# A change to a kernel

A Trainium2 kernel in raw Bass. Each change is traced through the code before it is run; then its result is given, and at the end why.

## The inputs

The reference program's inputs, by name, type and shape:

~~~text
x: float32 [1250, 1024]
src: int32 [40000]
dst: int32 [40000]
edge_type_8: int32 [40000]
L0_gnn_weight: float32 [8, 1024, 1024]
L0_gnn_root: float32 [1024, 1024]
L0_gnn_bias: float32 [1024]
L0_gnn_w_gate: float32 [2048, 1024]
L0_gnn_b_gate: float32 [1024]
L0_ffn_Wr: float32 [8, 1024]
L0_ffn_br: float32 [8]
L0_ffn_W1: float32 [8, 512, 1024]
L0_ffn_b1: float32 [8, 512]
L0_ffn_W2: float32 [8, 1024, 512]
L0_ffn_b2: float32 [8, 1024]
L0_ffn_gamma: float32 [1024]
L0_ffn_beta: float32 [1024]
~~~

## The kernel

This version passes the check below. Parts that the changes do not touch are left out, as marked.

~~~python
import itertools
from contextlib import ExitStack
import concourse.bass as bass
import concourse.mybir as mybir
from concourse.bass import IndirectOffsetOnAxis
F32 = mybir.dt.float32
F32R = mybir.dt.float32r
F16 = mybir.dt.float16
I32 = mybir.dt.int32
ALU = mybir.AluOpType
ACT = mybir.ActivationFunctionType
AX = mybir.AxisListType
P = 128
N, D, R, E, F = 1250, 1024, 8, 8, 512
HALF = 512
TILES = -(-N // P)
KD = D // P
KF = F // P
EDGES, EP = 40000, P
EC = -(-EDGES // EP)
PAD_DST = P * 4096
GROUP = 4
GROUPS = (EDGES + TILES * (GROUP * P - 1)) // (GROUP * P)
BLOCKS = GROUPS * GROUP
BLOCK_T = P
BLOCKS_T = (2 * N + E * (BLOCK_T - 1)) // BLOCK_T
TILES_T = BLOCKS_T
HALVES_E = 2 * E
RING = 4
B2_AT = (0, 32, 64)
B2_K = 72
BUCKETS = TILES * R
CHUNKS_R, CH_ROOT, CH_GATEX, CH_GATEU, CH_EXP = 2 * R, 2 * R, 2 * R + 2, 2 * R + 4, 2 * R + 6
CW = KD * HALF
PIECE = 1024
# ... lines 36 to 46 stand in the diff
PASSES = BLOCKS // SLOTS
UNITS = 4 * TILES
def rows(m):
    return min(P, N - m * P)
def program(nc, x, src, dst, etype, wchunks, bias, b_gate, wr, br, b1, b2, gamma, beta, out):
    ctx = ExitStack()
    with ctx:
        def sb(name, shape, dt=F32):
            return ctx.enter_context(nc.sbuf_tensor(name, shape, dt))
        def sem(name):
            return ctx.enter_context(nc.semaphore(name))
        y_dram = nc.dram_tensor("y_rows", (R * N, D), F32, kind="Internal").ap()
        zx_dram = nc.dram_tensor("zx_rows", (N, D), F32, kind="Internal").ap()
        x1_dram = nc.dram_tensor("x1_rows", (N, D), F32, kind="Internal").ap()
        t_dram = nc.dram_tensor("t_rows", (N, D), F32, kind="Internal").ap()
        o_dram = nc.dram_tensor("o_rows", (TILES_T * P, D), F32, kind="Internal").ap()
        sorted_dram = nc.dram_tensor("sorted_rows", (BLOCKS * P, 3), F32, kind="Internal").ap()
        we_dram = nc.dram_tensor("split_experts", (HALVES_E * P, 2 * CW), F32, kind="Internal").ap()
        local_dram = nc.dram_tensor("local_rows", (3 * P, P), F16, kind="Internal").ap()
        w_raw = sb("w_raw", [P, 2, PIECE])
        acc = sb("acc", [P, TILES, D])
        ident = sb("ident", [P, P])
        mean_all = sb("mean_all", [P, TILES])
        rstd_all = sb("rstd_all", [P, TILES])
        router = sb("router", [P, TILES, E])
        b1_sb = sb("b1_sb", [P, E, KF])
        wr_raw = sb("wr_raw", [P, KD, E])
        wr_hi = sb("wr_hi", [P, KD, E], F32R)
        wr_lo = sb("wr_lo", [P, KD, E], F32R)
        br_bc = sb("br_bc", [P, E])
        stats = sb("stats", [P, 2, 2, 6])
        aggr = sb("aggr", [P, 2, 2])
        rs = sb("rs", [P, 2, 4])
        b1_here = sb("b1_here", [P, 2, KF])
        weights = ctx.enter_context(ExitStack())
        w_hi = weights.enter_context(nc.sbuf_tensor("w_hi", [P, 2, CW], F32R))
        w_lo = weights.enter_context(nc.sbuf_tensor("w_lo", [P, 2, CW], F32R))
        sorting = ctx.enter_context(ExitStack())
        def sort_sb(name, shape, dt=F32):
            return sorting.enter_context(nc.sbuf_tensor(name, shape, dt))
        sort_row = sort_sb("sort_row", [P, BLOCKS], I32)
        sort_local = sort_sb("sort_local", [P, BLOCKS])
        sort_recip = sort_sb("sort_recip", [P, BLOCKS])
        group_tile = sort_sb("group_tile", [P, GROUPS], I32)
        gate_word = sort_sb("gate_word", [1, 2])
        operands = ctx.enter_context(ExitStack())
        xnT_hi = operands.enter_context(nc.sbuf_tensor("xnT_hi", [P, KD, N], F32R))
        xnT_lo = operands.enter_context(nc.sbuf_tensor("xnT_lo", [P, KD, N], F32R))
        products = ctx.enter_context(ExitStack())
        work = products.enter_context(nc.sbuf_tensor("work", [P, 4096], F32))
        psum = ctx.enter_context(nc.psum_tensor("psum", [P, 8, HALF], F32))
        bank = [psum[:, i, :] for i in range(8)]
        w_ready_hi, w_ready_lo = sem("w_ready_hi"), sem("w_ready_lo")
        w_loaded = [sem("w_loaded0"), sem("w_loaded1")]
        landed = [sem(f"landed{i}") for i in range(SLOTS)]
        PLACED = [16 * len(range(i, EC, IN_FLIGHT)) for i in range(IN_FLIGHT)]
# ... lines 103 to 106 left out
        def wait_after_first(eng, semaphore, count):
            if not isinstance(count, int) or count > 0:
                eng.wait_ge(semaphore, count)
# ... lines 110 to 163 left out
        with ExitStack() as stage:
# ... lines 165 to 205 left out
            def _(v):
                link = chained(v)
                def lo_parts(m):
                    for q in range(2):
                        v.wait_ge(hi_done, 2 * m + q + 1)
                        src_t = four(4 + 2 * (m % 2) + q, rows(m))
                        cols = slice(m * P, m * P + rows(m))
                        v.tensor_tensor(xnT_lo[:, 4 * q:4 * q + 4, cols], src_t,
                                        xnT_hi[:, 4 * q:4 * q + 4, cols].bitcast(F32), ALU.subtract)\
# ... lines 215 to 236 left out
                def hi_parts(m):
                    act.wait_ge(t_done, m + 1)
                    for q in range(2):
                        src_t = four(4 + 2 * (m % 2) + q, rows(m))
                        act.activation(xnT_hi[:, 4 * q:4 * q + 4, m * P:m * P + rows(m)], src_t, ACT.Copy)\
                            .then_inc(hi_done, 1)
                def evac(m):
                    act.wait_ge(mm_done, m + 1)
                    if m >= 4:
                        act.wait_ge(y_stored[m % 4], 16 * (m // 4))
                    act.activation(stage_y[:rows(m), m % 4, :], bank[m % 4][:rows(m), :], ACT.Copy)\
                        .then_inc(evac_done, 1)
                for m in range(TILES):
                    a, rm = m % 2, rows(m)
                    act.wait_ge(var_ready, m + 1)
                    act.activation(rs[:rm, a, 1:2], rs[:rm, a, 0:1], ACT.Sqrt).then_inc(std_ready, 1)
                    if m < 2:
                        for q in (2 * m, 2 * m + 1):
                            hi_piece(act, 0, 0, q)
                    if m >= 1:
                        hi_parts(m - 1)
                    if m in (2, 4, 6, 8):
                        hi_piece(act, 1, 1, m // 2 - 1)
                    if m >= 3:
                        evac(m - 3)
                hi_parts(TILES - 1)
                for m in range(TILES - 3, TILES):
                    evac(m)
            @block.tensor
            def _(pe):
                def products(m):
                    pe.wait_ge(lo_done, 2 * (m + 1))
                    if m == 0:
                        pe.wait_ge(w_ready_hi, PIECES)
                        pe.wait_ge(w_ready_lo, PIECES)
                    if m >= 4:
                        pe.wait_ge(evac_done, m - 3)
                    tile_products(pe, 0, m, bank[m % 4])
                pe.wait_ge(id1, 1)
                for m in range(TILES):
                    pe.wait_ge(xn_ready, m + 1)
                    if m >= 2:
                        pe.wait_ge(lo_done, 2 * (m - 1))
                    rm = rows(m)
                    for k in range(KD):
                        t = transpose(pe, bank[4 + 2 * (m % 2) + k // 4][:, (k % 4) * P:(k % 4) * P + rm],
                                      xn[:rm, m % 4, k * P:(k + 1) * P], rm)
                    t.then_inc(t_done, 1)
                    if m >= 1:
                        products(m - 1)
                products(TILES - 1)
        EARLY = 4
        index = acc[:, :, :].rearrange("p t d -> p (t d)")
        used = [0]
        def carve(words, dt=F32):
            at = used[0]
            used[0] += words
            assert used[0] <= TILES * D
            ap = index[:, at:at + words]
            return ap if dt == F32 else ap.bitcast(dt)
        e_dest = carve(EC, I32)
        e_rec = carve(3 * EC).rearrange("p (c w) -> p c w", w=3)
        e_bucket, e_count = carve(EC), carve(LOOKS * LOOK)
        two_f, part_f = carve(2 * BUCKETS), carve(1)
        counts_h = carve(BUCKETS, F16)
        local_t = carve(3 * P // 2, F16).rearrange("p (g n) -> p g n", g=3)
        first_reused = used[0]
# ... lines 304 to 321 stand in the diff
        x_raw = carve(2 * PIECE).rearrange("p (s n) -> p s n", s=2)
        x_hi, x_lo = carve(PIECE, F32R), carve(PIECE, F32R)
        X_PIECES = HALVES_E * PIECES
        X_AT = [(c, m) for c in range(EARLY, RELATION_CHUNKS - 1) for m in range(TILES)
                if m % 2 == 0 or m == TILES - 1 and c >= EARLY + 2]
        EXPERT_PIECE = {at: p for p, at in enumerate(X_AT[:X_PIECES])}
        PREFIX_BANK, LOCAL_BANK, COUNT_BANK = bank[6], bank[5], bank[7]
        gather_first = 2
        with ExitStack() as stage:
            def ssem(name):
                return stage.enter_context(nc.semaphore(name))
            edges_in, iota_done, edges_ready = ssem("p_edges"), ssem("p_iota"), ssem("p_eready")
            tri_done, totals_done, prefix_done = ssem("p_tri"), ssem("p_totals"), ssem("p_prefix")
            pads_made, pads_stored, dest_ready = ssem("p_pads"), ssem("p_padst"), ssem("p_dest")
            hot_ready, hot_used = ssem("p_hot"), ssem("p_hotused")
            local_turned, local_copied, local_stored = ssem("p_lturn"), ssem("p_lcopy"), ssem("p_lst")
            spread_in = [ssem("p_spread0"), ssem("p_spread1")]
            counts_ready, spread_hot, look_done, look_read = (
                ssem("p_counts"), ssem("p_spreadhot"), ssem("p_look"), ssem("p_lookread"))
            recs_ready, bias_in = ssem("p_recs"), ssem("p_bias")
            sorted_in, pool_ch, sorted_out = ssem("p_sorted"), ssem("p_poolch"), ssem("p_sortedout")
            x_in = [ssem("x_in0"), ssem("x_in1")]
            x_hi_done, x_lo_done = ssem("x_hi"), ssem("x_lo")
            x_hi_stored, x_lo_stored = ssem("x_hist"), ssem("x_lost")
# ... lines 346 to 356 stand in the diff
            @block.sync
            def _(sp):
                for ap, of in ((e_src, src), (e_dst, dst), (e_type, etype)):
                    sp.dma_start(ap, of).then_inc(edges_in, 16)
                sp.wait_ge(pads_made, 1)
                sp.dma_start(sorted_dram.rearrange("(p j) w -> p j w", p=P), l_rec).then_inc(pads_stored, 16)
                def load_spread(n):
                    if n == 0:
                        sp.wait_ge(local_copied, 3)
                        sp.dma_start(local_dram.rearrange("(g c) n -> c g n", g=3), local_t).then_inc(local_stored, 16)
                        sp.wait_ge(local_stored, 16)
                        sp.wait_ge(pads_stored, 16)
                    if n >= 2:
                        sp.wait_ge(look_done, n - 1)
                    cols = look_cols(n)
                    of = local_dram[cols.start:cols.stop, :].rearrange("c n -> (c n)").unsqueeze(0)
                    sp.dma_start(spread[:, n % 2, 0:len(cols) * P], of.to_broadcast([P, len(cols) * P]))\
                        .then_inc(spread_in[n % 2], 16)
                def load_expert_piece(p):
                    h, q = p // PIECES, p % PIECES
                    sp.dma_start(x_raw[:, p % 2, :], wchunks[(CH_EXP + h) * P:(CH_EXP + h + 1) * P, q * PIECE:(q + 1) * PIECE])\
                        .then_inc(x_in[p % 2], 16)
                def store_expert_piece(p):
                    h, q = p // PIECES, p % PIECES
                    for k, (of, made, stored) in enumerate(((x_hi, x_hi_done, x_hi_stored), (x_lo, x_lo_done, x_lo_stored))):
                        sp.wait_ge(made, p + 1)
                        sp.dma_start(we_dram[h * P:(h + 1) * P, k * CW + q * PIECE:k * CW + (q + 1) * PIECE],
                                     of.bitcast(F32)).then_inc(stored, 16)
                def chunk(r, c, s):
                    for m in range(TILES):
                        t = TILES * s + m
                        p = EXPERT_PIECE.get((c, m))
                        if p == 0:
                            sp.wait_ge(counts_ready, 1)
                            load_expert_piece(0)
                        if p is not None and p >= 1:
                            store_expert_piece(p - 1)
                        if p is not None and p + 1 < X_PIECES:
                            load_expert_piece(p + 1)
# ... lines 396 to 402 stand in the diff
                        sp.dma_start(y_dram[bass.ds(r * N + m * P, rows(m)), s * HALF:(s + 1) * HALF],
                                     stage_y[:rows(m), t % 4, :]).then_inc(y_stored[t % 4], 16)
                        if m in (1, 3, 5, 7):
                            q = (m - 1) // 2 + 2
                            raw_free(sp, 4 * (c + 1) + q)
                            load_piece(sp, c + 1 + q // 4, q % 4)
                chunk(0, 1, 1)
                for r in range(1, R):
                    for s in range(2):
                        chunk(r, 2 * r + s, s)
                sp.wait_ge(sorted_out, 1)
                sp.wait_ge(x_hi_stored, 16 * X_PIECES)
                sp.wait_ge(x_lo_stored, 16 * X_PIECES)
                for m in range(TILES):
                    sp.dma_start(acc[:, m, :], bias[0:1, :].to_broadcast([P, D])).then_inc(bias_in, 16)
                sp.wait_ge(bias_in, 16 * TILES)
                for i in range(4):
                    sp.wait_ge(y_stored[i], 16 * 5 * R)
            @block.scalar
            def _(act):
                def chunk(c, s):
                    for m in range(TILES):
                        t = TILES * s + m
                        act.wait_ge(mm_done, c * TILES + m + 1)
                        act.wait_ge(y_stored[t % 4], 16 * 5 * (c // 2) + 16 * (t // 4))
                        act.activation(stage_y[:rows(m), t % 4, :], bank[t % 4][:rows(m), :], ACT.Copy)\
                            .then_inc(evac_done, 1)
                        if m in (1, 3, 5, 7):
                            hi_piece(act, c + 1, 1 - s, (m - 1) // 2)
                        p = EXPERT_PIECE.get((c, m))
                        if p is not None:
                            act.wait_ge(x_in[p % 2], 16 * (p // 2 + 1))
                            if p >= 1:
                                act.wait_ge(x_hi_stored, 16 * p)
                                act.wait_ge(x_lo_done, p)
                            act.activation(x_hi, x_raw[:, p % 2, :], ACT.Copy).then_inc(x_hi_done, 1)
                for c in range(1, RELATION_CHUNKS):
                    chunk(c, c % 2)
            @block.tensor
            def _(pe):
                def prefix():
                    pe.wait_ge(totals_done, 1)
                    pe.wait_ge(tri_done, 1)
                    pe.matmul(PREFIX_BANK[:, 0:TILES], tri, e_totals, start=True, stop=True)
                    pe.matmul(PREFIX_BANK[:, TILES:2 * TILES], ones, e_totals, start=True, stop=True)\
                        .then_inc(prefix_done, 1)
                def turn_local():
                    pe.wait_ge(edges_ready, 1)
                    for g in range(3):
                        w = min(P, EC - g * P)
                        transpose(pe, LOCAL_BANK[:w, g * P:(g + 1) * P], e_loc[:, g * P:g * P + w])\
                            .then_inc(local_turned, 1)
                def counts(n):
                    pe.wait_ge(hot_ready, n + 1)
# ... lines 457 to 472 stand in the diff
                def chunk(c, s):
                    pe.wait_ge(w_ready_hi, 4 * c + 4)
                    pe.wait_ge(w_ready_lo, 4 * c + 4)
                    for m in range(TILES):
                        pe.wait_ge(evac_done, c * TILES + m - 3)
                        tile_products(pe, s, m, bank[(TILES * s + m) % 4])
                        if isinstance(c, int):
# ... lines 480 to 489 stand in the diff
                with pe.Fori(EARLY, R) as r:
                    for s in range(2):
                        chunk(2 * r + s, s)
            @block.vector
            def _(v):
                link = chained(v)
                v.memset(local_t, 0.0)
                v.memset(l_rec[:, :, 0].bitcast(I32), Y_PAD)
                v.memset(l_rec[:, :, 1:3], 0.0).then_inc(pads_made, 1)
                v.wait_ge(edges_in, 48)
                v.tensor_copy(e_srcf, e_src)
                v.tensor_copy(e_typef, e_type)
                v.memset(e_ones, 1.0)
                v.tensor_scalar(e_loc_i, e_dst, P - 1, None, ALU.bitwise_and)
                link(v.tensor_scalar(e_tile_i, e_dst, P.bit_length() - 1, None, ALU.logical_shift_right))
                v.tensor_copy(e_loc, e_loc_i)
                link(v.tensor_copy(e_tile, e_tile_i))
                link(v.scalar_tensor_tensor(out=e_bucket, in0=e_tile, scalar=float(R), in1=e_typef,
                                            op0=ALU.mult, op1=ALU.add))
                v.wait_ge(iota_done, 3)
                v.tensor_copy(lane_f, lane_i)
                v.tensor_copy(part_f, part_i)
                v.tensor_copy(group_f, group_i)
                for h in range(2):
                    i = v.tensor_copy(two_f[:, h * BUCKETS:(h + 1) * BUCKETS], lane_i[:, 0:BUCKETS])
                link(i)
                v.memset(e_scan, 0.0).then_inc(edges_ready, 1)
                link(v.tensor_scalar(e_pos, e_tile, float(TILES), float(1 << 20), ALU.is_ge, ALU.mult))
                link(v.tensor_scalar(e_pos, e_pos, -1.0, None, ALU.add))
                for t in range(TILES):
                    i = v.tensor_scalar(e_mask, e_tile, float(t), 0.0, ALU.is_equal, ALU.add,
                                        accum_out=e_totals[:, t:t + 1])
# ... lines 522 to 535 stand in the diff
                    v.wait_ge(local_turned, 3)
                    for g in range(3):
                        w = min(P, EC - g * P)
                        v.tensor_copy(local_t[:w, g, :], LOCAL_BANK[:w, g * P:(g + 1) * P]).then_inc(local_copied, 1)
                def table():
                    v.wait_ge(hot_used, BATCHES)
                    link(v.tensor_copy(count_i, COUNT_BANK[:, 0:BUCKETS]))
                    v.tensor_scalar(count_hi, count_i, 0xFFFF00, None, ALU.bitwise_and)
                    link(v.tensor_scalar(count_i, count_i, 0xFF, None, ALU.bitwise_and))
                    v.tensor_copy(counts_h[:, 0:BUCKETS], count_i)
                    v.tensor_copy(counts_h[:, BUCKETS:2 * BUCKETS], count_hi).then_inc(counts_ready, 1)
                def starts():
                    v.wait_ge(prefix_done, 1)
                    v.tensor_copy(t_off, PREFIX_BANK[:, 0:TILES])
                    link(v.tensor_copy(t_count, PREFIX_BANK[:, TILES:2 * TILES]))
                    link(v.tensor_scalar(t_count, t_count, float(GROUP * P - 1), None, ALU.add))
                    link(v.tensor_copy(t_int, t_count))
                    link(v.tensor_scalar(t_int, t_int, (GROUP * P).bit_length() - 1, None, ALU.logical_shift_right))
                    link(v.tensor_copy(t_groups, t_int))
                    link(v.memset(t_start, 0.0))
                    for t in range(1, TILES):
                        link(v.tensor_tensor(t_start[:, t:t + 1], t_start[:, t - 1:t], t_groups[:, t - 1:t], ALU.add))
                    link(v.scalar_tensor_tensor(out=t_off, in0=t_start, scalar=float(GROUP * P), in1=t_off,
                                                op0=ALU.mult, op1=ALU.add))
                    link(v.memset(l_tile, 0.0))
                    for t in range(1, TILES):
                        link(v.scalar_tensor_tensor(out=l_tile, in0=group_f, scalar=t_start[:, t:t + 1], in1=l_tile,
                                                    op0=ALU.is_ge, op1=ALU.add))
                    link(v.tensor_copy(group_tile[:, :], l_tile))
                def positions(first, last):
                    for t in range(first, last):
                        link(v.tensor_scalar(e_mask, e_tile, float(t), None, ALU.is_equal))
                        link(v.tensor_tensor_scan(e_scan, e_ones, e_mask, 0.0, ALU.mult, ALU.add))
                        link(v.scalar_tensor_tensor(out=e_scan, in0=e_scan, scalar=t_off[:, t:t + 1], in1=e_mask,
                                                    op0=ALU.add, op1=ALU.mult))
                        link(v.tensor_tensor(e_pos, e_pos, e_scan, ALU.add))
                def records():
                    link(v.tensor_copy(e_tile_i, e_pos))
                    v.tensor_scalar(e_loc_i, e_tile_i, P - 1, None, ALU.bitwise_and)
                    link(v.tensor_scalar(e_tile_i, e_tile_i, P.bit_length() - 1, None, ALU.logical_shift_right))
                    v.tensor_copy(e_scan, e_loc_i)
                    link(v.tensor_copy(e_pos, e_tile_i))
                    link(v.scalar_tensor_tensor(out=e_scan, in0=e_scan, scalar=float(BLOCKS), in1=e_pos,
                                                op0=ALU.mult, op1=ALU.add))
                    v.tensor_copy(e_dest, e_scan)
                    link(v.scalar_tensor_tensor(out=e_srcf, in0=e_typef, scalar=float(N), in1=e_srcf,
                                                op0=ALU.mult, op1=ALU.add))
                    v.tensor_copy(e_rec[:, :, 0].bitcast(I32), e_srcf)
                    v.tensor_copy(e_rec[:, :, 1], e_loc).then_inc(dest_ready, 1)
                def compare(n):
                    w = len(look_cols(n)) * P
                    v.wait_ge(spread_in[n % 2], 16 * (n // 2 + 1))
                    at = spread[:, n % 2, 0:w]
                    v.tensor_scalar(at, at, part_f[:, 0:1], None, ALU.is_equal).then_inc(spread_hot, 1)
                def read(n):
                    v.wait_ge(look_done, n + 1)
                    cols = look_cols(n)
                    for q, col in enumerate(cols):
# ... lines 594 to 601 stand in the diff
                def sort_out():
                    v.wait_ge(sorted_in, 16)
                    v.tensor_copy(sort_row[:, :], l_rec[:, :, 0].bitcast(I32))
                    v.tensor_copy(sort_local[:, :], l_rec[:, :, 1])
                    link(v.tensor_copy(sort_recip[:, :], l_rec[:, :, 2]))
                    v.tensor_copy(sort_local[:, 0:1], l_rec[:, 0:1, 1]).then_inc(sorted_out, 1)
# ... lines 608 to 614 stand in the diff
                            for n in hist_batches(c, m):
# ... lines 616 to 628 stand in the diff
                        if p is not None:
                            if p >= 1:
                                v.wait_ge(x_lo_stored, 16 * p)
                            v.wait_ge(x_hi_done, p + 1)
                            v.tensor_tensor(x_lo, x_raw[:, p % 2, :], x_hi.bitcast(F32), ALU.subtract).then_inc(x_lo_done, 1)
                        if (c, m) == (RELATION_CHUNKS - 1, TILES - 1):
                            sort_out()
                for c in range(1, RELATION_CHUNKS):
                    chunk(c, c % 2)
            @block.gpsimd
            def _(pool):
                pool.memset(tri, 1.0).then_inc(pool_ch, 1)
                pool.memset(ones, 1.0).then_inc(pool_ch, 1)
                pool.memset(gate_word[:, :], 0.0).then_inc(pool_ch, 1)
                pool.iota(lane_i, pattern=[[1, P]], base=0, channel_multiplier=0).then_inc(iota_done, 1)
                pool.iota(part_i, pattern=[[0, 1]], base=0, channel_multiplier=1).then_inc(iota_done, 1)
                pool.iota(group_i, pattern=[[1, GROUPS]], base=0, channel_multiplier=0).then_inc(iota_done, 1)
                pool.wait_ge(pool_ch, 3)
                pool.affine_select(out=tri, in_=tri, compare_op=ALU.is_gt, fill=0.0, base=0,
                                   pattern=[[1, P]], channel_multiplier=-1).then_inc(tri_done, 1)
                pool.wait_ge(pads_stored, 16)
                pool.wait_ge(dest_ready, 1)
                for c in range(EC):
                    if c % IN_FLIGHT == 0:
                        if c > 0:
                            for i in range(IN_FLIGHT):
                                pool.wait_ge(landed[i], 16 * (c // IN_FLIGHT))
                        pool.wait_ge(recs_ready, min(EC - 1, c + IN_FLIGHT - 1) // LOOK + 1)
                        pool.tensor_tensor(gate_word[:, 1:2], gate_word[:, 0:1], gate_word[:, 0:1], ALU.add)\
                            .then_inc(pool_ch, 1)
                        pool.wait_ge(pool_ch, 4 + c // IN_FLIGHT)
                    pool.indirect_dma_start(sorted_dram, IndirectOffsetOnAxis(ap=e_dest[:, c:c + 1], axis=0),
                                            e_rec[:, c, :], None, bounds_check=BLOCKS * P - 1, oob_is_err=False)\
                        .then_inc(landed[c % IN_FLIGHT], 16)
                for i in range(IN_FLIGHT):
                    pool.wait_ge(landed[i], PLACED[i])
                pool.dma_start(l_rec, sorted_dram.rearrange("(p j) w -> p j w", p=P)).then_inc(sorted_in, 16)
        products.close()
        def slot_of(b):
            return (w_hi if b < SLOTS // 2 else w_lo)[:, 1, b % (SLOTS // 2) * D:(b % (SLOTS // 2) + 1) * D]
        def direct(j):
            return j % SLOTS == SLOTS - 1
        SPLIT_NO = list(itertools.accumulate((not direct(j) for j in range(BLOCKS)), initial=0))
        DIRECT_NO = list(itertools.accumulate((direct(j) for j in range(BLOCKS)), initial=0))
        SPLIT_AT = [j for j in range(BLOCKS) if not direct(j)]
        DIRECT_AT = [j for j in range(BLOCKS) if direct(j)]
        UNIT_AT = {-1: 0}
        for u in range(1, UNITS):
            UNIT_AT[u - 1 + u // TILES] = u
        PIECES_AT = {TILES - 1: RELATION_CHUNKS + 1, 2 * TILES: RELATION_CHUNKS + 2, 3 * TILES + 1: RELATION_CHUNKS + 3,
                     4 * TILES + 2: CH_GATEU}
        def pieces_in(i):
            return [(PIECES_AT[i], q) for q in range(PIECES)] if i in PIECES_AT else []
# ... lines 682 to 695 left out
        with ExitStack() as stage:
# ... lines 697 to 700 left out
            y_hi = ssb("y_hi", [P, 2, D], F32R)
            hot = ssb("hot", [P, 2, GROUP, P], F32R)
            hot_scaled = ssb("hot_scaled", [P, 2, P])
            lanes, lanes_i = ssb("lanes", [P, P]), ssb("lanes_i", [P, P], I32)
# ... lines 705 to 764 left out
            def _(v):
# ... lines 766 to 777 left out
                for i in range(PASSES):
                    pieces = pieces_in(i)
                    for h in range(2):
# ... lines 781 to 784 left out
                        v.tensor_tensor(hot[:, h, 0:splits, :], lanes[:, :].unsqueeze(1).to_broadcast([P, splits, P]),
                                        sort_local[:, GROUP * g:GROUP * g + splits].unsqueeze(2).to_broadcast([P, splits, P]),
# ... lines 787 to 862 left out
        with ExitStack() as stage:
# ... lines 864 to 867 left out
            x_s = ssb("x_s", [P, 2, D])
            z_s = ssb("z_s", [P, 2, D])
# ... lines 870 to 892 left out
            def _(sp):
# ... lines 894 to 898 left out
                sp.dma_start(br_bc[:, :], br[0:1, :].to_broadcast([P, E])).then_inc(wr_in, 16)
# ... lines 900 to 911 left out
            def _(act):
                def hi(m, done, out_sem, b):
                    act.wait_ge(done, m + 1)
# ... lines 915 to 947 left out
            def _(pool):
                for s in range(TILES):
                    a, rm = s % 2, rows(s)
                    pool.wait_ge(zx_in[a], 16 * (s // 2 + 1))
                    pool.dma_start(z_s[:rm, a, :], b_gate[0:1, :].to_broadcast([rm, D]), accum_op=ALU.add)\
                        .then_inc(zx_shifted[a], 16)
            @block.tensor
            def _(pe):
                def transposed(m, b, done):
# ... lines 957 to 959 left out
                    t.then_inc(done, 1)
# ... lines 961 to 1010 left out
            def _(v):
                link = chained(v)
                link(v.memset(router[:, :, :], 0.0))
                def lo(m, hi_sem, out_sem, b):
                    for q in range(2):
                        v.wait_ge(hi_sem, 2 * m + q + 1)
                        cols = slice(m * P, m * P + rows(m))
                        v.tensor_tensor(opT_lo[:, 4 * q:4 * q + 4, cols], four(b + q, rows(m)),
                                        opT_hi[:, 4 * q:4 * q + 4, cols].bitcast(F32), ALU.subtract)\
# ... lines 1020 to 1063 left out
        place_i = route_sb("place_i", [P, COLS], I32)
        token_at = route_sb("token_at", [P, TILES_T], I32)
        expert_of = route_sb("expert_of", [P, BLOCKS_T], I32)
        par_of, need_of = route_sb("par_of", [P, BLOCKS_T], I32), route_sb("need_of", [P, BLOCKS_T], I32)
        end_of, row_of = route_sb("end_of", [P, E], I32), route_sb("row_of", [P, E], I32)
        route_w = route_sb("route_w", [P, TILES, B2_K])
        t_s = route_sb("t_s", [P, 2, D])
# ... lines 1071 to 1076 left out
        with ExitStack() as stage:
# ... lines 1078 to 1082 left out
            lane_i, lane_f = ssb("lane_i", [P, P], I32), ssb("lane_f", [P, P])
            before_i, before = ssb("before_i", [P, E, E], I32), ssb("before", [P, E, E])
            token_i, token_f = ssb("token_i", [P, TILES], I32), ssb("token_f", [P, TILES])
# ... lines 1086 to 1091 left out
            blocks_f, blocks_i = ssb("blocks_f", [P, E]), ssb("blocks_i", [P, E], I32)
            block_end, start = ssb("block_end", [P, E]), ssb("start", [P, E])
            place = ssb("place", [P, COLS])
            low_i, high_i = ssb("low_i", [P, COLS], I32), ssb("high_i", [P, COLS], I32)
            low_f, high_f = ssb("low_f", [P, COLS]), ssb("high_f", [P, COLS])
            hot_low = ssb("hot_low", [P, COLS, P], F16)
            hot_high, hot_token = ssb("hot_high", [P, COLS, TILES_T]), ssb("hot_token", [P, COLS, TILES_T], F16)
            listed, empty = ssb("listed", [P, TILES_T]), ssb("empty", [P, TILES_T])
            past = ssb("past", [P, BLOCKS_T, E - 1])
            used, last, turn = ssb("used", [P, E]), ssb("last", [P, E]), ssb("turn", [P, E])
            match, by_end, turn_i = ssb("match", [P, E, E]), ssb("by_end", [P, E, E]), ssb("turn_i", [P, BLOCKS_T], I32)
# ... lines 1103 to 1106 left out
            def _(pool):
                pool.memset(r_tri[:, :], 1.0).then_inc(made, 1)
                pool.memset(r_ones[:, :], 1.0).then_inc(made, 1)
                pool.iota(lane_i[:, :], pattern=[[1, P]], base=0, channel_multiplier=0).then_inc(made, 1)
# ... lines 1111 to 1138 left out
            def _(v):
# ... lines 1140 to 1142 left out
                link(v.tensor_tensor(lg, lg, br_bc[:, :].unsqueeze(1).to_broadcast([P, TILES, E]), ALU.add))
                v.reduce_max(top[:, :], lg, axis=AX.X)
                mine, other = lg.unsqueeze(3).to_broadcast(four_d), lg.unsqueeze(2).to_broadcast(four_d)
# ... lines 1146 to 1151 left out
                link(v.tensor_copy(lane_f[:, :], lane_i[:, :]))
                link(v.tensor_scalar(before[:, :, :], before[:, :, :], 0.0, None, ALU.is_lt))
                link(v.tensor_tensor(same[:, :, :, :], same[:, :, :, :],
                                     before[:, :, :].unsqueeze(1).to_broadcast(four_d), ALU.mult))
# ... lines 1156 to 1184 left out
                link(v.tensor_tensor(past[:, :, :], lane_f[:, 0:BLOCKS_T].unsqueeze(2).to_broadcast([P, BLOCKS_T, E - 1]),
                                     start[:, 1:E].unsqueeze(1).to_broadcast([P, BLOCKS_T, E - 1]), ALU.is_ge))
# ... lines 1187 to 1189 left out
                link(v.scalar_tensor_tensor(out=prefix[:, :, :], in0=start[:, :].unsqueeze(1).to_broadcast([P, COLS, E]),
# ... lines 1191 to 1198 left out
                v.tensor_tensor(hot_low[:, :, :], lane_f[:, :].unsqueeze(1).to_broadcast([P, COLS, P]),
                                low_f[:, :].unsqueeze(2).to_broadcast([P, COLS, P]), ALU.is_equal)
                link(v.tensor_tensor(hot_high[:, :, :], lane_f[:, 0:TILES_T].unsqueeze(1).to_broadcast([P, COLS, TILES_T]),
                                     high_f[:, :].unsqueeze(2).to_broadcast([P, COLS, TILES_T]), ALU.is_equal))
                for k in range(2):
                    at = slice(k * TILES, (k + 1) * TILES)
                    i = v.tensor_tensor(hot_token[:, at, :], hot_high[:, at, :],
                                        token_f[:, :].unsqueeze(2).to_broadcast([P, TILES, TILES_T]), ALU.mult)
                i.then_inc(hot_ready, 1)
                v.tensor_scalar(used[:, :], blocks_f[:, :], 1.0, None, ALU.min)
                link(v.tensor_scalar(last[:, :], block_end[:, :], block_end[:, E - 1:E], float(BLOCKS_T), ALU.is_ge, ALU.mult))
                link(v.memset(used[:, 0:2], 1.0))
                v.tensor_tensor(last[:, :], last[:, :], block_end[:, :], ALU.max)
                v.tensor_tensor(past[:, :, :], past[:, :, :], used[:, 0:E - 1].unsqueeze(1).to_broadcast([P, BLOCKS_T, E - 1]),
                                ALU.mult)
                link(v.tensor_tensor_scan(turn[:, :], ones_c[:, 0:E], used[:, :], 0.0, ALU.mult, ALU.add))
                link(v.tensor_tensor(turn[:, :], turn[:, :], used[:, :], ALU.subtract))
                v.reduce_sum(listed[:, 0:BLOCKS_T], past[:, :, :], axis=AX.X)
                link(v.tensor_tensor(match[:, :, :], lane_f[:, 0:E].unsqueeze(2).to_broadcast([P, E, E]),
                                     turn[:, :].unsqueeze(1).to_broadcast([P, E, E]), ALU.is_equal))
                v.tensor_scalar(last[:, :], last[:, :], float(-BLOCKS_T), None, ALU.add)
                link(v.tensor_tensor(match[:, :, :], match[:, :, :], used[:, :].unsqueeze(1).to_broadcast([P, E, E]), ALU.mult))
                v.tensor_copy(turn_i[:, :], listed[:, 0:BLOCKS_T])
                v.tensor_scalar(need_of[:, :], listed[:, 0:BLOCKS_T], 1.0, None, ALU.add)
                v.tensor_tensor(by_end[:, :, :], match[:, :, :], last[:, :].unsqueeze(1).to_broadcast([P, E, E]), ALU.mult)
                link(v.tensor_tensor(match[:, :, :], match[:, :, :], lane_f[:, 0:E].unsqueeze(1).to_broadcast([P, E, E]), ALU.mult))
# ... lines 1225 to 1230 left out
                for k in range(2):
                    of = chosen[:, k * TILES:(k + 1) * TILES, :]
                    i = v.tensor_tensor(of, of, weight_of[:, k, :].unsqueeze(2).to_broadcast([P, TILES, E]), ALU.mult)
# ... lines 1234 to 1246 left out
        with ExitStack() as stage:
# ... lines 1248 to 1254 left out
            o_s = ssb("o_s", [P, D])
            b2_s = ssb("b2_s", [B2_K, D], F32R)
# ... lines 1257 to 1268 left out
            def _(sp):
# ... lines 1270 to 1272 left out
                sp.dma_start(gamma_bc, gamma[0:1, :].to_broadcast([P, D])).then_inc(const_in, 16)
                for n in range(HALVES_E):
                    if n >= RING:
                        done = s2_done if n % 2 else s1_done
# ... lines 1277 to 1280 left out
                        sp.wait_ge(done, end)
# ... lines 1282 to 1286 left out
            def _(pool):
# ... lines 1288 to 1296 left out
                for m in range(TILES):
                    pool.dma_start(x1_dram[m * P:m * P + rows(m), :], beta[0:1, :].to_broadcast([rows(m), D]),
# ... lines 1299 to 1304 left out
            def _(act):
# ... lines 1306 to 1311 left out
                def output(b):
# ... lines 1313 to 1319 left out
                    act.activation(o_s[:, HALF:D], bank[1], ACT.Copy).then_inc(o_read, 1)
# ... lines 1321 to 1390 left out
            def _(pe):
# ... lines 1392 to 1410 left out
                def second(b, par, need):
# ... lines 1412 to 1415 left out
                    for q in range(2):
                        n = 0
                        for x_, k2 in ((hT_hi, 0), (hT_hi, 1), (hT_lo, 0)):
                            for k in range(KF):
                                at = k * D + q * HALF
# ... lines 1421 to 1464 left out
        with ExitStack() as stage:
# ... lines 1466 to 1470 left out
            o_in = ssb("o_in", [P, SL, 2, D])
            x1_s = ssb("x1_s", [P, TILES, D])
# ... lines 1473 to 1540 left out
_OUTS = [((N, D), "float32")]
def kernel(**inputs):
# ... lines 1543 to 1547 left out
    def edges(name, fill):
        e = np.full(EP * EC, fill, np.int32)
        e[:EDGES] = a(name)
        return e.reshape(EP, EC)
# ... lines 1552 to 1559 left out
    chunks += halves(root) + halves(gate[D:]) + halves(gate[:D])
    for e in range(E):
        chunks.append(w1[e].T.reshape(KD, P, F).transpose(1, 0, 2).reshape(P, -1))
        chunks.append(w2[e].T.reshape(KF, P, D).transpose(1, 0, 2).reshape(P, -1))
    arrays = {
# ... lines 1565 to 1567 left out
        "bias": a("L0_gnn_bias").reshape(1, D), "b_gate": a("L0_gnn_b_gate").reshape(1, D),
# ... lines 1569 to 1572 left out
        "gamma": a("L0_ffn_gamma").reshape(1, D), "beta": a("L0_ffn_beta").reshape(1, D),
# ... lines 1574 to 1583 left out
~~~

## The check

Each version is built for the chip and then run in the instruction-level simulator with its race detector on. The run must end, and the outputs must be finite and agree with the reference within bounds. A version can fail by a data race, a semaphore race, a deadlock, NaN or inf, wrong values, a read of memory that it has not written, or a refusal by the build. The simulator fills memory that was never written with NaN and refuses most reads of bytes that still belong to an earlier tile. The race detector takes semaphore waits and drains, with what follows from them, as order. Queue order serves between TensorE's matmuls and transposes, except in the row-tile case below; on another engine it does not order a compute instruction's write after an earlier compute instruction's read, whatever the distance. It also counts as data races, when nothing orders them, two engines on one PSUM bank and 32-partition quadrant, reads included; two matmuls from different row tiles of one tiling mode into one bank and quadrant; and two Pool instructions in which different Q7 cores both read or both write the same 16 partitions, the cores being counted from each operand's start partition. A wait on an engine's compute instruction covers its earlier compute instructions. Most reads of SBUF or PSUM bytes last written under another tensor's name are refused, padding included.

## Change 1, to the kernel above

~~~diff
--- before.py
+++ after.py
@@ -36,11 +36,12 @@
 PIECES = CW // PIECE
 EPS = 1e-5
 Y_PAD = 1 << 20
-HOT_BATCH = 4
+HOT_BATCH, HOT_SLOTS = 4, 8
 BATCHES = -(-EC // HOT_BATCH)
 BATCHES_PER_TILE = 3
 LOOK = 12
 LOOKS = -(-EC // LOOK)
+HIST_STEP = 2
 HIST_CHUNK, LOOK_CHUNK, RELATION_CHUNKS = 1, 4, 2 * R
 IN_FLIGHT = 8
 SLOTS = 8
@@ -304,18 +305,16 @@
         e_src, e_dst, e_type = (carve(EC, I32) for _ in range(3))
         e_loc_i, e_tile_i = (carve(EC, I32) for _ in range(2))
         e_srcf, e_typef, e_loc, e_tile = (carve(EC) for _ in range(4))
-        e_mask, e_scan, e_pos, e_ones = (carve(EC) for _ in range(4))
+        e_pos, e_ones = carve(EC), carve(EC)
+        e_mask, e_scan = e_src.bitcast(F32), e_type.bitcast(F32)
         e_totals, t_count, t_groups, t_start, t_off = (carve(TILES) for _ in range(5))
         t_int = carve(TILES, I32)
         group_i, group_f, l_tile = carve(GROUPS, I32), carve(GROUPS), carve(GROUPS)
-        lane_i, lane_f, part_i, part_f = carve(P, I32), carve(P), carve(1, I32), carve(1)
-        two_f = carve(2 * BUCKETS)
+        lane_i, lane_f, part_i = carve(P, I32), carve(P), carve(1, I32)
         tri, ones = carve(P), carve(P)
-        hot_bucket = carve(4 * HOT_BATCH * BUCKETS // 2, F16).rearrange("p (s b n) -> p s b n", s=4, b=HOT_BATCH)
-        hot_local = carve(4 * HOT_BATCH * P // 2, F16).rearrange("p (s b n) -> p s b n", s=4, b=HOT_BATCH)
-        local_t = carve(3 * P // 2, F16).rearrange("p (g n) -> p g n", g=3)
+        hot_bucket = carve(HOT_SLOTS * HOT_BATCH * BUCKETS // 2, F16).rearrange("p (s b n) -> p s b n", s=HOT_SLOTS, b=HOT_BATCH)
+        hot_local = carve(HOT_SLOTS * HOT_BATCH * P // 2, F16).rearrange("p (s b n) -> p s b n", s=HOT_SLOTS, b=HOT_BATCH)
         count_i, count_hi = carve(BUCKETS, I32), carve(BUCKETS, I32)
-        counts_h = carve(BUCKETS, F16)
         spread = work[:, 2048:2048 + 2 * LOOK * P // 2].bitcast(F16).rearrange("p (s n) -> p s n", s=2)
         l_rec = work[:, 2048:2048 + 3 * BLOCKS].rearrange("p (j w) -> p j w", w=3)
         used[0] = first_reused
@@ -346,11 +345,11 @@
             block = stage.enter_context(nc.Block())
             def step_of(c, m):
                 return (c - HIST_CHUNK) * TILES + m
-            def hist_batches(c, m):
-                n = BATCHES_PER_TILE * (step_of(c, m) - 1)
+            def hist_batches(c, m, late=0):
+                n = BATCHES_PER_TILE * (step_of(c, m) - HIST_STEP - late)
                 return range(max(0, n), max(0, min(BATCHES, n + BATCHES_PER_TILE)))
-            def look_batch(c, m):
-                n = (c - LOOK_CHUNK) * TILES + m
+            def look_batch(c, m, late=0):
+                n = (c - LOOK_CHUNK) * TILES + m - late
                 return n if 0 <= n < LOOKS else None
             def look_cols(n):
                 return range(n * LOOK, min(EC, (n + 1) * LOOK))
@@ -396,7 +395,7 @@
                         if p == X_PIECES - 1:
                             store_expert_piece(p)
                         if isinstance(c, int):
-                            ahead = look_batch(c + (m + 2) // TILES, (m + 2) % TILES)
+                            ahead = look_batch(c, m, -1)
                             if ahead is not None:
                                 load_spread(ahead)
                         sp.wait_ge(evac_done, c * TILES + m + 1)
@@ -457,16 +456,17 @@
                     for q in range(HOT_BATCH):
                         col = n * HOT_BATCH + q
                         if col < EC:
-                            i = pe.matmul(COUNT_BANK[:, 0:BUCKETS], hot_local[:, n % 4, q, :], hot_bucket[:, n % 4, q, :],
+                            i = pe.matmul(COUNT_BANK[:, 0:BUCKETS], hot_local[:, n % HOT_SLOTS, q, :], hot_bucket[:, n % HOT_SLOTS, q, :],
                                           start=(col == 0), stop=(col == EC - 1))
                     i.then_inc(hot_used, 1)
                 def looks(n):
                     pe.wait_ge(spread_hot, n + 1)
-                    wait_after_first(pe, look_read, n)
                     if n == 0:
                         pe.wait_ge(counts_ready, 1)
                         pe.wait_ge(local_copied, 3)
                     for q in range(len(look_cols(n))):
+                        if n >= 1 and q % (LOOK // 2) == 0:
+                            pe.wait_ge(look_read, 2 * n - 1 + q // (LOOK // 2))
                         i = pe.matmul(bank[4 + q // 3][:, q % 3 * 2 * BUCKETS:(q % 3 + 1) * 2 * BUCKETS],
                                       spread[:, n % 2, q * P:(q + 1) * P], counts_h, start=True, stop=True)
                     i.then_inc(look_done, 1)
@@ -480,10 +480,10 @@
                             if (c, m) == (HIST_CHUNK, 3):
                                 prefix()
                                 turn_local()
-                            for n in hist_batches(c, m):
+                            for n in hist_batches(c, m, 1):
                                 counts(n)
-                            if look_batch(c, m) is not None:
-                                looks(look_batch(c, m))
+                            if look_batch(c, m, 1) is not None:
+                                looks(look_batch(c, m, 1))
                 chunk(1, 1)
                 for c in range(2, 2 * EARLY):
                     chunk(c, c % 2)
@@ -522,14 +522,14 @@
                     link(i)
                 v.memset(e_scan, 0.0).then_inc(totals_done, 1)
                 def hots(n):
-                    if n >= 4:
-                        v.wait_ge(hot_used, n - 3)
+                    if n >= HOT_SLOTS:
+                        v.wait_ge(hot_used, n - HOT_SLOTS + 1)
                     cols = slice(n * HOT_BATCH, min(EC, (n + 1) * HOT_BATCH))
                     b = cols.stop - cols.start
-                    v.tensor_tensor(hot_bucket[:, n % 4, 0:b, :],
+                    v.tensor_tensor(hot_bucket[:, n % HOT_SLOTS, 0:b, :],
                                     lane_f[:, 0:BUCKETS].unsqueeze(1).to_broadcast([P, b, BUCKETS]),
                                     e_bucket[:, cols].unsqueeze(2).to_broadcast([P, b, BUCKETS]), ALU.is_equal)
-                    v.tensor_tensor(hot_local[:, n % 4, 0:b, :], lane_f.unsqueeze(1).to_broadcast([P, b, P]),
+                    v.tensor_tensor(hot_local[:, n % HOT_SLOTS, 0:b, :], lane_f.unsqueeze(1).to_broadcast([P, b, P]),
                                     e_loc[:, cols].unsqueeze(2).to_broadcast([P, b, P]), ALU.is_equal)\
                         .then_inc(hot_ready, 1)
                 def turned():
@@ -594,8 +594,9 @@
                         at = bank[4 + q // 3][:, q % 3 * 2 * BUCKETS:(q % 3 + 1) * 2 * BUCKETS]
                         i = v.scalar_tensor_tensor(out=at, in0=two_f, scalar=e_bucket[:, col:col + 1], in1=at,
                                                    op0=ALU.is_equal, op1=ALU.mult, accum_out=e_count[:, col:col + 1])
-                    i.then_inc(look_read, 1)
-                    v.wait_ge(look_read, n + 1)
+                        if q == LOOK // 2 - 1 or q == len(cols) - 1:
+                            i.then_inc(look_read, 1 if len(cols) > LOOK // 2 else 2)
+                    v.wait_ge(look_read, 2 * n + 2)
                     at = slice(cols.start, cols.stop)
                     link(v.tensor_scalar(e_count[:, at], e_count[:, at], 1.0, None, ALU.max))
                     v.reciprocal(e_rec[:, at, 2], e_count[:, at]).then_inc(recs_ready, 1)
@@ -608,7 +609,7 @@
                 side = {(HIST_CHUNK, 3): [turned], (HIST_CHUNK, 5): [starts],
                         (HIST_CHUNK + 1, 2): [lambda: positions(0, 3)], (HIST_CHUNK + 1, 6): [lambda: positions(3, 6)],
                         (HIST_CHUNK + 2, 0): [lambda: positions(6, 8)], (HIST_CHUNK + 2, 2): [lambda: positions(8, TILES)],
-                        (HIST_CHUNK + 2, 4): [records], (HIST_CHUNK + 2, 8): [table]}
+                        (HIST_CHUNK + 2, 4): [records], (LOOK_CHUNK, 0): [table]}
                 def chunk(c, s):
                     for m in range(TILES):
                         if isinstance(c, int):
@@ -616,13 +617,11 @@
                                 hots(n)
                             for of in side.get((c, m), ()):
                                 of()
-                            k = look_batch(c, m)
+                            k, done = look_batch(c, m), look_batch(c, m, 2)
+                            if done is not None:
+                                read(done)
                             if k is not None:
                                 compare(k)
-                            if k is not None and k >= 1:
-                                read(k - 1)
-                            if k == LOOKS - 1:
-                                read(k)
                         if m in (1, 3, 5, 7):
                             lo_piece(v, c + 1, 1 - s, (m - 1) // 2)
                         p = EXPERT_PIECE.get((c, m))
~~~

### Trace

1. Hunks in order.
 - Constants: HOT_SLOTS = 8 and HIST_STEP = 2.
 - Carving: e_mask and e_scan become views of e_src and e_type. The late copies of part_f, two_f, local_t and counts_h go. hot_bucket and hot_local get 8 slots.
 - hist_batches and look_batch gain `late`.
 - Sync: `ahead` is one step instead of two.
 - PE counts(): slot index modulo 8. looks(): waits on look_read by halves.
 - PE chunk: counts and looks run one step late.
 - Vector hots(): waits and slots modulo 8. read(): look_read rises twice per batch. table moves to (4,0). read runs two steps after compare and precedes it in the step.

2. Space. EC = 313, BUCKETS = 80, TILES = 10, GROUPS = 45110 // 512 = 88, LOOKS = 27, BATCHES = 79. Words before first_reused: 313 + 939 + 313 + 324 + 160 + 1 + 80 + 192 = 2322. After it: 939 + 626 + 1252 + 626 + 50 + 10 + 264 + 257 + 256 = 4280, then hot_bucket 8·4·80/2 = 1280, hot_local 8·4·128/2 = 2048, counts 160. The total is 2322 + 7768 = 10090, and `assert used[0] <= TILES * D` allows 10240. It fits.

3. Do the removed names still exist? `two_f, part_f = carve(2 * BUCKETS), carve(1)`, `counts_h = carve(BUCKETS, F16)` and `local_t` stand above first_reused; the removed lines only redefined them. counts_h has 80 words, so 160 F16, which covers `counts_h[:, BUCKETS:2 * BUCKETS]`. Writers precede readers: `v.tensor_copy(part_f, part_i)`, the two_f copies, `v.memset(local_t, 0.0)`, table. These now lie outside the x_raw area, so expert pieces cannot overwrite counts_h while looks run.

4. Does the alias of e_scan on e_type, and e_mask on e_src, break a read? The sources are read by `v.tensor_copy(e_srcf, e_src)` and `v.tensor_copy(e_typef, e_type)`. Vector queue order alone would not order the later write. But `link(v.tensor_scalar(e_tile_i, ...))` and further links follow before `v.memset(e_scan, 0.0).then_inc(edges_ready, 1)`, and a wait on an instruction covers earlier ones. The e_mask writes come later still. The DMA writes of both were waited for by `v.wait_ge(edges_in, 48)`. All printed later reads use e_srcf and e_typef. The tensor name is acc throughout. The body of chained is left out; its use as a wait is what the name and every call imply.

5. Expert buffers: x_raw, x_hi and x_lo cover 4096 words from first_reused, overlapping e_src to part_i and the start of tri. Are those dead? Sync waits `counts_ready` before piece 0 at (4,0). table follows every hots (lane_f), starts and records on the vector engine, and tri's PE read is behind prefix_done. hot_bucket starts at 4280, past the area. Closed.

6. Histogram trips. hots: n = 3·(step − 2): steps 0 and 1 give range(0, 0), step 2 gives 0..2, step 28 = (3,8) gives 78 alone. counts: steps 3 to 29, so (3,9) handles 78, col 312 being `stop`. table at (4,0) waits hot_used 79, reached by PE at (3,9), which needs only hots of (3,8). Slots: hots(8) waits hot_used 1, meaning counts(0), the last reader of slot 0. In step 4 the vector engine needs counts(0) from PE step 3. PE at (1,3) first runs prefix and turn_local, on vector work done before the chunks and, for prefix, also on GpSimd's tri_done; starts and turned do not precede what PE needs. No cycle.

7. Look trips. The base step is (4,0). compare(n) runs at step n, looks(n) at n+1, read(n) at n+2. The last are compare(26) at (6,6), looks at (6,7), read at (6,8); PE unrolls c up to 7. Sync loads n at step n−1, load 0 at (3,9), where (3−4)·10+9+1 = 0.

8. Can a cycle form? At step 5: sync load_spread(6) waits look_done 5, from looks(4) on PE step 5. looks(4) waits spread_hot 5 (vector step 4) and look_read 7 and 8, from read(3) at vector step 5. read(3) waits look_done 4, PE step 4. read precedes compare(5), whose load was issued at sync step 4 and needed looks(3), PE step 4. PE's tile products precede looks in the step, so scalar evacuation is not held by looks. Expert waits on vector and scalar at a step need sync's store at the top of that step, ahead of load_spread. Each dependency goes to an earlier step or an earlier place in the same one. With the order compare-before-read the chain would be tighter; here it closes.

9. Bank ordering. read(n) uses banks 4..7, three columns each. Increments follow q = 5 and q = 11, so values are 2n+1 and 2n+2. looks(n) waits 2n−1 at q = 0 and 2n at q = 6. The first half uses banks 4 and 5, the second 6 and 7, so PE may write 4 and 5 while the vector engine still works on 6 and 7: different banks, which the Trainium skill's PSUM page measures as clean. read(n) itself waits for the whole looks(n) through look_done n+1. At looks(0), bank 7's count data was read before counts_ready, bank 5's before local_copied 3, bank 6's in the linked starts, which precedes table.

10. The last batch has 313 − 312 = 1 column: q = 0 is `len(cols) - 1`, and it increments by 2, to 54 = 2·26+2. Only the vector engine raises look_read, so no foreign increment can meet a wait. Is an increment of 2 legal? The Trainium skill's overview says compute semaphores increment by 1. No printed line shows the builder rejecting another amount, and then_inc takes a value. This stays a small open risk for the build.

11. Spread slots: load n waits look_done n−1, so PE finished slot n%2 of n−2, after compare n−2 through spread_hot. l_rec shares these bytes; sync waits pads_stored before load 0, and the final pool load follows recs_ready 27, hence looks(26). e_count after the last half is covered by `v.wait_ge(look_read, 2 * n + 2)`.

12. Weighing: no race, cycle or overlap was found. The riskiest new access is PE overwriting banks 4 and 5 during the second half of read, closed by `pe.wait_ge(look_read, 2 * n - 1 + q // (LOOK // 2))`. The alias of e_scan on e_type is closed by the links before it. The only residue is the increment of 2. The forecast is a pass.

Verdict before the run: it passes the check (chance of passing: 86 in 100).

### Result

The version passed the check.

## Why change 1 passed

A near version failed with a data race:

~~~text
RaceCondition: Single-core race (core 0)
WRITE(acc) without proper synchronization with prior op READ(acc) which is DVE instruction #425, but this WRITE is only synchronized with DVE instructions through #424.
Prior Instruction I-6164 : DVE TensorScalarPtr wait:S[p_spread0]>=16 out=[dt.float16@work_set+4096:[[8192, 128], [1, 1536]]] in=[dt.float16@work_set+4096:[[8192, 128], [1, 1536]], dt.float32@acc_set+6346:[[10240, 128], [1, 1]]] op0=AluOpType.is_equal reverse0=False op1=AluOpType.bypass reverse1=False apply_transpose=False is_tensor_scalar_addr=False is_scalar_tensor_tensor=False is_tensor_tensor_scan=False negate_second_output=False  update:S[p_spreadhot]++1
[cut]
~~~

From that version to this one:

~~~diff
--- before.py
+++ after.py
@@ -37,5 +37,5 @@
 EPS = 1e-5
 Y_PAD = 1 << 20
-HOT_BATCH, HOT_SLOTS = 4, 6
+HOT_BATCH, HOT_SLOTS = 4, 8
 BATCHES = -(-EC // HOT_BATCH)
 BATCHES_PER_TILE = 3
@@ -293,5 +293,5 @@
             at = used[0]
             used[0] += words
-            print("USED", used[0], words)
+            assert used[0] <= TILES * D
             ap = index[:, at:at + words]
             return ap if dt == F32 else ap.bitcast(dt)
@@ -311,12 +311,9 @@
         t_int = carve(TILES, I32)
         group_i, group_f, l_tile = carve(GROUPS, I32), carve(GROUPS), carve(GROUPS)
-        lane_i, lane_f, part_i, part_f = carve(P, I32), carve(P), carve(1, I32), carve(1)
-        two_f = carve(2 * BUCKETS)
+        lane_i, lane_f, part_i = carve(P, I32), carve(P), carve(1, I32)
         tri, ones = carve(P), carve(P)
         hot_bucket = carve(HOT_SLOTS * HOT_BATCH * BUCKETS // 2, F16).rearrange("p (s b n) -> p s b n", s=HOT_SLOTS, b=HOT_BATCH)
         hot_local = carve(HOT_SLOTS * HOT_BATCH * P // 2, F16).rearrange("p (s b n) -> p s b n", s=HOT_SLOTS, b=HOT_BATCH)
-        local_t = carve(3 * P // 2, F16).rearrange("p (g n) -> p g n", g=3)
         count_i, count_hi = carve(BUCKETS, I32), carve(BUCKETS, I32)
-        counts_h = carve(BUCKETS, F16)
         spread = work[:, 2048:2048 + 2 * LOOK * P // 2].bitcast(F16).rearrange("p (s n) -> p s n", s=2)
         l_rec = work[:, 2048:2048 + 3 * BLOCKS].rearrange("p (j w) -> p j w", w=3)
~~~

The risk is the overlay: `used[0] = first_reused` lets `x_raw`, `x_hi` and `x_lo` take 4096 words over the early tables. Folding `e_mask` and `e_scan` into other tables moves everything carved after them 626 words nearer.

In the near version the removed line `lane_i, lane_f, part_i, part_f = carve(P, I32), carve(P), carve(1, I32), carve(1)` put `part_f` at word 2322 + 4024 = 6346, the message's `acc_set+6346`. `x_lo` covers words 5394 to 6417. The prior read is `compare`, whose scalar is `part_f`; the write is likely the `x_lo` subtract, since the message does not name it. `compare` runs from (4, 0) to (6, 6), while expert pieces start at (4, 0). Their chain starts from `sp.wait_ge(counts_ready, 1)`, which covers vector work through `table` but not later compares. The message states the rule: the write was synchronized only through #424, and the read is #425.

Here `two_f, part_f = carve(2 * BUCKETS), carve(1)` stands before `first_reused`, so both lie outside the overlay. What still lies under it is last read before `counts_ready`. In the earlier passing kernel the 626 words of `e_mask` and `e_scan` put the late `part_f` at 2322 + 4650 = 6972, beyond the overlay.

On a chip. No chip run of this version is shown, and a pass in the simulator leaves that open.

The trace in hindsight. The forecast was right. Steps 3 and 5 decided it together: `two_f`, `part_f` and `counts_h` sit below `first_reused`, and the tables under the expert buffers are dead once `counts_ready` is met. Step 3 names `counts_h` as the table spared; the near run reports `part_f`, which the same step lists among the tables kept outside. The pass settles the doubt of step 10: the build accepts an increment of 2 on a compute semaphore. Step 4 rested on the unprinted body of `chained`.

To carry over. When a change removes or shrinks carvings inside an overlaid region, recompute the offset of every later table against the overlay's end, and ask whether any table now inside it is read after the semaphore that admits the overlay's first write.
